# A change to a kernel

A Trainium2 kernel in raw Bass. Each change is traced through the code before it is run; then its result is given, and at the end why.

## The inputs

From the reference program:

~~~python
kernel_name = 'mk_flamingo_gated_d1_seqx_r4_d6c0cb'
~~~

The reference program's inputs, by name, type and shape:

~~~text
x: float32 [8, 256, 256]
ctx_1024: float32 [8, 120, 256]
mask_Bx1xS2_bk0: bool [8, 1, 120]
g_xattn: float32 [1]
g_ffn: float32 [1]
L0_xattn_W_out: float32 [256, 256]
L0_xattn_scale: float32 []
L0_xattn_log_C: float32 []
L0_ffn_W_gate: float32 [256, 8]
L0_ffn_W_in: float32 [8, 256, 1024]
L0_ffn_b_in: float32 [8, 1024]
L0_ffn_W_out: float32 [8, 1024, 256]
L0_ffn_b_out: float32 [8, 256]
~~~

## The kernel

This version passes the check below. Parts that the changes do not touch are left out, as marked.

~~~python
import math
from contextlib import ExitStack
import concourse.bass as bass
from concourse import mybir
def flamingo_layer(nc, x, keys_dram, vals_dram, mask_cols, scalars, wo_t, w_gate, w_in, b_in,
                   w_out, b_out, out):
    f32 = mybir.dt.float32
    f32r = mybir.dt.float32r
    bf16 = mybir.dt.bfloat16
    i32 = mybir.dt.int32
    u32 = mybir.dt.uint32
    u8 = mybir.dt.uint8
# ... lines 13 to 15 left out
    P = 128
    B, S, D = x.shape
    NK = vals_dram.shape[1]
    H = 16
    DH = D // H
    DC = D // P
    ST = S // P
    NT = B * ST
    TOK = B * S
    E = w_gate.shape[1]
    F = w_in.shape[2]
    FC = F // P
    TOPK = 2
# ... lines 29 to 32 left out
    ROWS = 32
    RG = P // ROWS
    PH = ROWS // DH
    SUMS = DC * PH * ST
    CH = H // DC
    AT_START = 18
    SLOT = 256
    SS = SLOT // P
# ... lines 41 to 46 stand in the diff
    EARLY = 2
    CLOSED = B - 3
    LOADS = [(0, ST), (ST, 2 * ST), (2 * ST, NT // 2), (NT // 2, NT)]
    HP = FC // 2
    slots_dram = nc.dram_tensor("slot_rows", (E * CAP, PAY), f32, kind="Internal").ap()
    with ExitStack() as stack:
        first_half = stack.enter_context(ExitStack())
        def sb(name, shape, dt=f32, until=stack):
            return until.enter_context(nc.sbuf_tensor(name, shape, dt))
        def sem(name):
            return stack.enter_context(nc.semaphore(name))
        def pair_of(make):
            return [make(0), make(1)]
        x_all = sb("x_all", [P, NT, D])
# ... lines 61 to 67 left out
        xn = sb("xn", [P, ST, D])
        bn1 = sb("bn1", [P, ST, 6])
        mv1 = sb("mv1", [P, ST, 2])
        ve1 = sb("ve1", [P, ST])
        rstd1 = sb("rstd1", [P, ST])
        bn2 = sb("bn2", [P, ST, 6])
        mv2 = sb("mv2", [P, ST, 2])
# ... lines 75 to 81 stand in the diff
        gap = sb("gap", [P, ST])
        euler = sb("euler", [P, ST])
        egap = sb("egap", [P, ST])
        den = sb("den", [P, ST])
        onehot = sb("onehot", [P, TOPK, ST, E])
        member = sb("member", [P, ST, E], bf16)
        base = sb("base", [P, ST, E])
# ... lines 89 to 95 stand in the diff
        tok_id = sb("tok_id", [P, NT])
        e_iota = sb("e_iota", [P, TOPK * ST, E])
        first_row = sb("first_row", [P, E])
        t_iota = sb("t_iota", [P, E, NB])
        filled = sb("filled", [P, E])
        more = sb("more", [P, E, NB])
# ... lines 102 to 105 left out
        plan = sb("plan", [1, 4 * E], i32)
        TOTAL = 2 * E - 1
        w_in_raw = pair_of(lambda i: sb(f"w_in_raw{i}", [P, DC, F]))
        w_out_raw = pair_of(lambda i: sb(f"w_out_raw{i}", [P, FC, D]))
        w_in_sb = [sb("w_in_sb0", [P, 2, DC, F], f32r)]
        w_out_sb = [sb("w_out_sb0", [P, 2, FC, D], f32r)]
        b_in_sb = sb("b_in_sb", [P, E, FC])
        b_in_now = pair_of(lambda i: sb(f"b_in_now{i}", [P, FC]))
        warm = sb("warm", [P, 1])
        b_out_sb = sb("b_out_sb", [P, E, D])
        pad = sb("pad", [P, SS, PAY])
        tail = sb("tail", [P, SS, PAY - D])
        second = sb("second", [P, SS])
        wdiff = sb("wdiff", [P, SS])
        wgt = sb("wgt", [P, SS])
        dest_f = sb("dest_f", [P, SS])
        dest_i = sb("dest_i", [P, SS], i32)
        probs = sb("probs", [NK, 2, H, S], until=first_half)
        keys_raw = sb("keys_raw", [P, B, DC * PH, NK], until=first_half)
        keys = pair_of(lambda i: sb(f"keys{i}", [P, 2, DC * PH, NK], f32r, until=first_half))
# ... lines 126 to 128 left out
        q_t = pair_of(lambda i: sb(f"q_t{i}", [P, 2, DC, S], f32r, until=first_half))
# ... lines 130 to 132 left out
        wo_sb = sb("wo_sb", [P, DC, D], until=first_half)
        first_half.close()
        w_in_sb.append(sb("w_in_sb1", [P, 2, DC, F], f32r))
        w_out_sb.append(sb("w_out_sb1", [P, 2, FC, D], f32r))
        xs = sb("xs", [P, SS, PAY])
        xs_t = sb("xs_t", [P, 2, DC, SLOT], f32r)
        hid = sb("hid", [P, FC, SLOT])
        hid_parts = sb("hid_parts", [P, 2, FC, SLOT], f32r)
        y_sb = sb("y_sb", [P, SS, D])
        b_wgt = sb("b_wgt", [P, SS, D])
        bank = stack.enter_context(nc.psum_tensor("bank", [P, 8, 512], f32))
        SC = bank[:, 0:4, :]
        TQ = bank[:, 4, :]
        AT = bank[:, 5, :]
        AV = bank[:, 6, :]
        SV = bank[:, 7, 0:P]
# ... lines 149 to 155 stand in the diff
        XT = bank[:, 4, :]
        YB = [bank[:, 6 + s, :] for s in range(SS)]
        def sems(*names):
            return [sem(n) for n in names]
        x_in = [sem(f"x_in{c}") for c in range(len(LOADS))]
        scal_in, mask_in, wo_in, wg_in, bias_in = sems("scal_in", "mask_in", "wo_in", "wg_in", "bias_in")
        keys_in = [sem(f"keys_in{b}") for b in range(B)]
        vals_in = [sem(f"vals_in{b}") for b in range(B)]
# ... lines 164 to 172 left out
        proj_done, x2_done, bn2_done, mv2_done, ve2_done, rstd2_done, xn2_done = sems(
            "proj_done", "x2_done", "bn2_done", "mv2_done", "ve2_done", "rstd2_done", "xn2_done")
        t2_done, xn2_t_done, gate_done, topv_done, topi_done, gap_done, egap_done = sems(
            "t2_done", "xn2_t_done", "gate_done", "topv_done", "topi_done", "gap_done", "egap_done")
        idx_done, w_done = sems("idx_done", "w_done")
        onehot_done, member_done, rank_done, base_done, rank_read, pos_done, picked_done, den_done = sems(
            "onehot_done", "member_done", "rank_done", "base_done", "rank_read", "pos_done", "picked_done",
# ... lines 180 to 186 stand in the diff
            "w_in_high", "w_out_high", "w_split", "second_out", "gelu_high", "gelu_full", "hid_low", "xs_high")
        b_in_done, xs_in, xs_free, tx_done, xs_t_done, h_done, y_done, y_sb_done = sems(
            "b_in_done", "xs_in", "xs_free", "tx_done", "xs_t_done", "h_done", "y_done", "y_sb_done")
        meta_step, b_wgt_done, y_sent = sems("meta_step", "b_wgt_done", "y_sent")
        front_out, closed, next_high, next_low = sems("front_out", "closed", "next_high", "next_low")
        x_view = x.rearrange("b (s p) d -> p (b s) d", p=P)
        slots_view = slots_dram.rearrange("(e t s p) w -> e t p s w", e=E, s=SS, p=P)
        sums_view = out[0:TOK, :].rearrange("(t p) d -> p t d", p=P)
        w_in_view = w_in.rearrange("e (c p) f -> e p c f", p=P)
# ... lines 196 to 201 stand in the diff
            row = eng.value_load(plan[0:1, bass.ds(e + 2 * E, 1)], min_val=0, max_val=(E - 1) * CAP + SLOT + TOK)
            eng.dma_start(slots_dram[bass.ds(row, SLOT), :].rearrange("(s p) w -> p s w", p=P), pad[:, :, :]
                          ).then_inc(done, 16)
        block = stack.enter_context(nc.Block())
        @block.sync
        def _(sp):
            def load_x(c):
                t0, t1 = LOADS[c]
                sp.dma_start(x_all[:, t0:t1, :], x_view[:, t0:t1, :]).then_inc(x_in[c], 16)
            def load_keys(b):
                sp.dma_start(keys_raw[:, b, :, :], keys_dram[b]).then_inc(keys_in[b], 16)
            def load_vals(b):
                sp.dma_start(vals[:, b, :, :], vals_dram[b]).then_inc(vals_in[b], 16)
# ... lines 215 to 229 left out
            sp.wait_ge(pad_done, 2 + SS)
            for e in range(EARLY):
                sp.dma_start(slots_view[e, 0], pad[:, :, :]).then_inc(front_out, 16)
            for e in range(1, E):
                sp.dma_start(slots_view[e, 2], pad[:, :, :]).then_inc(second_out, 16)
            def base_rows(b):
                sp.wait_ge(x2_done, b + 1)
# ... lines 237 to 244 stand in the diff
            base_rows(B - 2)
            sp.wait_ge(xs_free, 2)
            sp.dma_start(xs[:, :, :], slots_view[1, 0]).then_inc(xs_in, 16)
            base_rows(B - 1)
            sp.wait_ge(w_split, 1)
            sp.dma_start(w_in_raw[0][:, :, :], w_in_view[2]).then_inc(w_in_in[0], 16)
# ... lines 251 to 258 stand in the diff
                with sp.Fori(0, count) as t:
                    sp.wait_ge(pad_out, e * 16 + 16)
                    sp.wait_ge(xs_free, first + t + 1)
                    sp.dma_start(xs[:, :, :], slots_view[e, t + 1]).then_inc(xs_in, 16)
                return first
            def next_weights(e, i, first):
                sp.wait_ge(w_split, first + 1)
                sp.dma_start(w_in_raw[i][:, :, :], w_in_view[e + 2]).then_inc(w_in_in[i], 16)
                sp.dma_start(w_out_raw[i][:, :, :], w_out_view[e + 2]).then_inc(w_out_in[i], 16)
            def slots_then(e, i, weights=True, more=True):
                first = load_slots(e)
                if more:
                    end_with_pad(sp, e + 1, pad_out)
# ... lines 272 to 275 left out
            end_with_pad(sp, 2, pad_out)
            sp.wait_ge(next_low, 2 * DC)
            sp.dma_start(w_in_raw[1][:, :, :], w_in_view[3]).then_inc(w_in_in[1], 16)
            sp.dma_start(w_out_raw[1][:, :, :], w_out_view[3]).then_inc(w_out_in[1], 16)
            with sp.Fori(1, NPAIR - 1) as i:
# ... lines 281 to 284 left out
            total = sp.value_load(plan[0:1, TOTAL:TOTAL + 1], min_val=E, max_val=MAXT)
            sp.wait_ge(xs_free, total + 1)
            sp.dma_start(xs[:, :, :], slots_view[0, 0]).then_inc(xs_in, 16)
            sp.wait_ge(base_out, 16 * B)
        @block.gpsimd
        def _(pool):
# ... lines 291 to 300 left out
            def rstd(b, mv, ve, done_in, ve_done, r, done_out):
                pool.wait_ge(done_in, b + 1)
                pool.tensor_scalar(ve[:, :], mv[:, :, 1], EPS, None, ALU.add).then_inc(ve_done, 1)
                pool.wait_ge(ve_done, b + 1)
                pool.tensor_tensor(r[:, :], ve[:, :], minus_half[:, :], ALU.pow).then_inc(done_out, 1)
# ... lines 306 to 313 stand in the diff
                pool.tensor_copy(pay[i][:, :, D + 2], idx[:, 0, :])
                pool.tensor_copy(pay[i][:, :, D + 3], tok_id[:, b * ST:(b + 1) * ST])
                pool.wait_ge(w_done, b + 1)
                pool.tensor_tensor(pay[i][:, :, D + 1], pay[i][:, :, D], egap[:, :], ALU.mult).then_inc(pay_done, 1)
                pool.wait_ge(pay_done, b + 1)
                pool.wait_ge(slots_done, b + 1)
                for k in range(TOPK):
# ... lines 321 to 330 stand in the diff
                if 0 <= b - 1 < B:
                    rstd(b - 1, mv2, ve2, mv2_done, ve2_done, rstd2, rstd2_done)
                if 0 <= b - 2:
                    send(b - 2, b + 3 if b + 3 < B else None)
                elif b + 3 < B:
                    rstd(b + 3, mv1, ve1, mv1_done, ve1_done, rstd1, rstd1_done)
            rstd(0, mv1, ve1, mv1_done, ve1_done, rstd1, rstd1_done)
            rstd(1, mv1, ve1, mv1_done, ve1_done, rstd1, rstd1_done)
# ... lines 339 to 346 left out
            rstd(2, mv1, ve1, mv1_done, ve1_done, rstd1, rstd1_done)
# ... lines 348 to 360 left out
            pool.iota(tok_id[:, :], [[P, NT]], channel_multiplier=1, **iota)
            pool.iota(e_iota[:, :, :], [[0, TOPK * ST], [1, E]], channel_multiplier=0, **iota)
            pool.iota(t_iota[:, :, :], [[0, E], [SLOT, NB]], channel_multiplier=0, **iota
                      ).then_inc(consts_done, 1)
            pool.memset(pad[:, :, 0:D + 2], 0.0).then_inc(pad_done, 1)
            pool.memset(pad[:, :, D + 2:D + 3], -1.0).then_inc(pad_done, 1)
            for s in range(SS):
                pool.iota(pad[:, s, D + 3:D + 4], [[0, 1]], base=TOK + s * P, channel_multiplier=1,
                          allow_small_or_imprecise_dtypes=True).then_inc(pad_done, 1)
            step(1)
            pool.wait_ge(pad_done, 2 + SS)
            pool.dma_start(out[TOK:TOK + SLOT, :].rearrange("(s p) d -> p s d", p=P), pad[:, :, 0:D]
                           ).then_inc(y_sent, 16)
# ... lines 374 to 381 stand in the diff
                    if later(t, EARLY):
                        after = value(pool, t * SS + (s + 2))
                        pool.wait_ge(plan_done, 1)
                        pool.wait_ge(y_sb_done, after)
                    else:
                        pool.wait_ge(y_sb_done, t * SS + (s + 2))
                    pool.indirect_dma_start(
                        out=out, out_offset=bass.IndirectOffsetOnAxis(ap=dest_i[:, s:s + 1], axis=0),
                        in_=y_sb[:, s, :], in_offset=None, compute_op=ALU.add).then_inc(y_sent, 16)
            def expert(e):
                first = pool.value_load(plan[0:1, bass.ds(e, 1)], min_val=0, max_val=MAXT)
                end = pool.value_load(plan[0:1, bass.ds(e + E, 1)], min_val=1, max_val=MAXT)
# ... lines 394 to 401 left out
        def _(act):
# ... lines 403 to 411 left out
            def queries(b):
# ... lines 413 to 415 left out
                act.activation(q_t[b % 2][:, 0, :, :], TQ.rearrange("p (c q) -> p c q", c=DC), ACT.Copy
                               ).then_inc(q_high, 1)
            def keep_values(b):
# ... lines 419 to 421 left out
                act.activation(att_t[:, :, :], AV.rearrange("p (c q) -> p c q", c=DC), ACT.Copy).then_inc(av_kept, 1)
# ... lines 423 to 436 left out
            def xn2_turned(b):
                act.wait_ge(t2_done, b + 1)
                if b >= 1:
                    act.wait_ge(gate_done, b)
                act.activation(xn2_t[:, :, :], TQ.rearrange("p (c q) -> p c q", c=DC), ACT.Copy
# ... lines 442 to 480 left out
            act.activation(w_out_sb[1][:, 0, :, :], w_out_raw[1][:, :, :], ACT.Copy).then_inc(next_high, 1)
            act.activation(warm[:, :], scal2[:, 0:1], ACT.Gelu)
            def gelus(i, t, pairs):
                for m in pairs:
                    act.wait_ge(h_done, t * HP + (m + 1))
                    for out, done in ((hid_parts[:, 0], gelu_high), (hid, gelu_full)):
                        for k in range(2):
                            ins = act.activation(out[:, 2 * m + k, :], HB[m][:, k * SLOT:(k + 1) * SLOT],
                                                 ACT.Gelu, bias=b_in_now[i][:, 2 * m + k:2 * m + k + 1])
                        ins.then_inc(done, 1)
# ... lines 491 to 494 left out
            gelus(1, 1, range(HP))
            def expert(e, i):
                first = act.value_load(plan[0:1, bass.ds(e, 1)], min_val=0, max_val=MAXT)
                end = act.value_load(plan[0:1, bass.ds(e + E, 1)], min_val=1, max_val=MAXT)
                act.wait_ge(b_in_done, e + 1)
                with act.Fori(first, end) as t:
                    gelus(i, t, range(HP))
# ... lines 502 to 506 left out
        def _(dve):
            def rows(b, s):
                return x_all[:, b * ST + s, :]
            def stats(b, bn, mv, bnd, mvd):
                for s in range(ST):
                    ins = dve.bn_stats(bn[:, s, :], rows(b, s))
                ins.then_inc(bnd, 1)
                dve.wait_ge(bnd, b + 1)
                for s in range(ST):
                    ins = dve.bn_aggr(mv[:, s, :], bn[:, s, :])
                ins.then_inc(mvd, 1)
            def stats1(b):
                stats(b, bn1, mv1, bn1_done, mv1_done)
            def norm1(b):
                dve.wait_ge(rstd1_done, b + 1)
                if b >= 1:
                    dve.wait_ge(tq_done, b)
                for s in range(ST):
                    ins = dve.tensor_scalar(xn[:, s, :], rows(b, s), mv1[:, s, 0:1], rstd1[:, s:s + 1],
                                            ALU.subtract, ALU.mult)
                ins.then_inc(xn_done, 1)
            def split_keys(b):
                if b >= 2:
                    dve.wait_ge(sc_done, (b - 1) * DC)
                dve.wait_ge(keys_in[b], 16)
                dve.tensor_copy(keys[b % 2][:, 0, :, :], keys_raw[:, b, :, :]).then_inc(khi_done, 1)
                dve.wait_ge(khi_done, b + 1)
                dve.tensor_tensor(keys[b % 2][:, 1, :, :], keys_raw[:, b, :, :], keys[b % 2][:, 0, :, :], ALU.subtract
                                  ).then_inc(klo_done, 1)
            def low_query(b):
                dve.wait_ge(q_high, b + 1)
                dve.tensor_tensor(q_t[b % 2][:, 1, :, :], TQ.rearrange("p (c q) -> p c q", c=DC), q_t[b % 2][:, 0, :, :],
                                  ALU.subtract).then_inc(q_low, 1)
# ... lines 540 to 544 left out
            def attend(b):
                dve.wait_ge(av_kept, b + 1)
                dve.wait_ge(rb_done, b + 1)
                dve.tensor_tensor(att_t[:, :, :], att_t[:, :, :], RB.rearrange("p (c q) -> p c q", c=DC), ALU.mult
                                  ).then_inc(att_done, 1)
            def residual(b):
                dve.wait_ge(proj_done, b + 1)
                both = x_all[:, b * ST:(b + 1) * ST, :]
                dve.scalar_tensor_tensor(both, AT.rearrange("p (s d) -> p s d", s=ST), scal2[:, 2:3], both,
                                         ALU.mult, ALU.add).then_inc(x2_done, 1)
# ... lines 555 to 565 stand in the diff
                dve.wait_ge(gate_done, b + 1)
                after = b + 1
                gt = gate_bank(b)
                for s in range(ST):
                    ins = dve.max(top_v[:, s, :], gt[:, s, :])
                ins.then_inc(topv_done, 1)
                dve.wait_ge(topv_done, after)
                for s in range(ST):
                    ins = dve.max_index(top_i[:, s, :], top_v[:, s, :], gt[:, s, :])
                ins.then_inc(topi_done, 1)
# ... lines 576 to 581 left out
                dve.tensor_copy(idx[:, :, :].rearrange("p k s -> p s k"), top_i[:, :, 0:TOPK]).then_inc(idx_done, 1)
                dve.wait_ge(idx_done, after)
                dve.tensor_tensor(onehot[:, :, :, :].rearrange("p k s e -> p (k s) e"),
                                  idx[:, :, :].rearrange("p k s -> p (k s)").unsqueeze(2).to_broadcast([P, TOPK * ST, E]),
                                  e_iota[:, :, :], ALU.is_equal).then_inc(onehot_done, 1)
                dve.wait_ge(onehot_done, after)
# ... lines 588 to 594 stand in the diff
                dve.wait_ge(rank_done, after)
                if b == CLOSED:
                    dve.wait_ge(closed, 1)
                rk = rank_bank(b)
                in_tile = rk[:, 0:ST * E].rearrange("p (s e) -> p s e", s=ST)
                of_tile = rk[:, ST * E:2 * ST * E].rearrange("p (s e) -> p s e", s=ST)
# ... lines 601 to 606 left out
                dve.tensor_tensor(base[:, 0, :], base[:, 1, :], of_tile[:, 1, :], ALU.add).then_inc(rank_read, 1)
                dve.tensor_tensor(picked[:, :, :, :].rearrange("p k s e -> p k (s e)"),
                                  onehot[:, :, :, :].rearrange("p k s e -> p k (s e)"),
                                  pos[:, :, :].rearrange("p s e -> p (s e)").unsqueeze(1).to_broadcast([P, TOPK, ST * E]),
                                  ALU.mult).then_inc(picked_done, 1)
                dve.wait_ge(picked_done, after)
                dve.tensor_reduce(slot_f[:, :, :].rearrange("p k s -> p (k s)"),
                                  picked[:, :, :, :].rearrange("p k s e -> p (k s) e"), axis=AX.X, op=ALU.add
                                  ).then_inc(slot_done, 1)
                dve.wait_ge(slot_done, after)
                dve.tensor_copy(slot_i[i][:, :, :], slot_f[:, :, :]).then_inc(slots_done, 1)
                if after == CLOSED:
                    dve.wait_ge(rank_read, after)
                    dve.tensor_tensor(base[:, 0, 0:EARLY], base[:, 0, 0:EARLY], first_row[:, 0:EARLY], ALU.max
                                      ).then_inc(closed, 1)
            def b_in_of(e, i):
                dve.tensor_copy(b_in_now[i][:, :], b_in_sb[:, bass.ds(e, 1), :].squeeze(1)).then_inc(b_in_done, 1)
            def first_weights(b):
# ... lines 625 to 627 left out
                if b == 4:
                    dve.wait_ge(w_out_in[0], 16)
                    dve.tensor_copy(w_out_sb[0][:, 0, :, :], w_out_raw[0][:, :, :]).then_inc(w_out_high, 1)
# ... lines 631 to 634 left out
                if b == 7:
# ... lines 636 to 639 left out
                    for c in range(2):
                        half = slice(c * HP, (c + 1) * HP)
                        ins = dve.tensor_tensor(w_out_sb[0][:, 1, half, :], w_out_raw[0][:, half, :],
                                                w_out_sb[0][:, 0, half, :], ALU.subtract)
                    ins.then_inc(w_split, 1)
            def half_of_w_in(i, c):
                return [w[:, bass.ds(c, 1), :].squeeze(1) for w in (w_in_raw[i], w_in_sb[i][:, 0, :, :], w_in_sb[i][:, 1, :, :])]
            def half_of_w_out(i, c):
                return [w[:, bass.ds(c * HP, HP), :] for w in (w_out_raw[i], w_out_sb[i][:, 0, :, :], w_out_sb[i][:, 1, :, :])]
# ... lines 649 to 652 left out
            def low_w_in(i, c, t):
                raw, high, low = half_of_w_in(i, c)
                dve.wait_ge(hid_low, t * HP + 1)
                dve.tensor_tensor(low, raw, high, ALU.subtract)
            def high_w_out(i, c, n, t):
                raw, high, _ = half_of_w_out(i, c)
                dve.wait_ge(w_out_in[i], n * 16 + 16)
                dve.tensor_copy(high, raw)
            def low_w_out(i, c, t):
                raw, high, low = half_of_w_out(i, c)
                dve.wait_ge(hid_low, t * HP + 2)
# ... lines 664 to 675 stand in the diff
            dve.wait_ge(shift_done, 1)
            dve.tensor_scalar(shift[:, :], shift[:, :], 0.0, None, ALU.min).then_inc(shift_done, 1)
            dve.wait_ge(shift_done, 2)
# ... lines 679 to 684 stand in the diff
            stats1(2)
            def step(b):
                if 0 <= b - 1 < B:
                    invert(b - 1)
                if b + 1 < B:
                    split_keys(b + 1)
                if 0 <= b - 1 < B:
                    attend(b - 1)
                if 0 <= b - 2:
                    choose(b - 2)
                if b + 2 < B:
                    norm1(b + 2)
                if b + 1 < B:
                    low_query(b + 1)
# ... lines 699 to 707 left out
                if b + 3 < B:
                    stats1(b + 3)
            step(0)
            dve.wait_ge(scal_done, 2)
            dve.wait_ge(x_in[3], 16)
# ... lines 713 to 717 left out
            def link(ins):
                count[0] += 1
                ins.then_inc(route_step, 1)
                dve.wait_ge(route_step, count[0])
            def make_plan():
                dve.wait_ge(rank_read, B)
                link(dve.tensor_tensor(filled[:, :], base[:, 0, :], first_row[:, :], ALU.subtract))
                link(dve.tensor_tensor(more[:, :, :], filled[:, :].unsqueeze(2).to_broadcast([P, E, NB]),
                                       t_iota[:, :, :], ALU.is_gt))
                link(dve.tensor_reduce(n_tiles[:, :], more[:, :, :], axis=AX.X, op=ALU.add))
                link(dve.tensor_tensor(n_tiles[:, :], n_tiles[:, :], least[:, :], ALU.max))
                link(dve.tensor_tensor_scan(n_scan[:, :], ones[:, 0:E], n_tiles[:, :], float(EARLY), ALU.mult, ALU.add))
                link(dve.tensor_tensor(start[:, :], n_scan[:, :], n_tiles[:, :], ALU.subtract))
                dve.tensor_copy(plan[0:1, 0:E], start[0:1, :])
# ... lines 732 to 741 stand in the diff
                if later(t, 1):
                    dve.wait_ge(meta_step, 5 * t)
                dve.tensor_copy(tail[:, :, :], xs[:, :, D:PAY]).then_inc(xs_free, 1)
            def meta(e, t):
                dve.wait_ge(xs_free, t + 2)
                dve.tensor_scalar(second[:, :], tail[:, :, 2], e_iota[:, 0, bass.ds(e, 1)], None, ALU.not_equal
# ... lines 748 to 754 left out
            def low(m, t):
                dve.wait_ge(gelu_full, t * HP + (m + 1))
                dve.tensor_tensor(hid_parts[:, 1, 2 * m:2 * m + 2, :], hid[:, 2 * m:2 * m + 2, :],
                                  hid_parts[:, 0, 2 * m:2 * m + 2, :], ALU.subtract).then_inc(hid_low, 1)
            def rows_out(e, t, splits=False):
                dve.wait_ge(meta_step, 5 * t + 5)
                for s in range(SS):
                    ins = dve.tensor_scalar(b_wgt[:, s, :], b_out_sb[:, bass.ds(e, 1), :].squeeze(1),
                                            wgt[:, s:s + 1], None, ALU.mult)
                ins.then_inc(b_wgt_done, 1)
                dve.wait_ge(y_sent, t * (16 * SS) + 16)
                ins = dve.tensor_copy(dest_i[:, :], dest_f[:, :])
                if not splits:
                    ins.then_inc(w_split, 1)
                dve.wait_ge(b_wgt_done, t + 1)
                for s in range(SS):
                    dve.wait_ge(y_done, t * SS + (s + 1))
                    dve.scalar_tensor_tensor(y_sb[:, s, :], YB[s][:, 0:D], wgt[:, s:s + 1], b_wgt[:, s, :],
                                             ALU.mult, ALU.add).then_inc(y_sb_done, 1)
# ... lines 774 to 776 left out
                dve.tensor_tensor(w_in_sb[1][:, 1, c, :], w_in_raw[1][:, c, :], w_in_sb[1][:, 0, c, :], ALU.subtract
                                  ).then_inc(next_low, 1)
            def low_next_w_out(c):
                if c == 0:
                    dve.wait_ge(next_high, 2)
                half = slice(c * HP, (c + 1) * HP)
# ... lines 783 to 790 stand in the diff
            choose(last - 1)
            norm2(last)
            slots(last - 1)
# ... lines 794 to 804 stand in the diff
                low_next_w_out(c)
            rows_out(0, 0)
            meta(1, 1)
            for m in range(HP):
                low(m, 1)
            turned(2)
            keep_tail(2)
            rows_out(1, 1)
            def expert(e, i, n, more=True):
                first = dve.value_load(plan[0:1, bass.ds(e, 1)], min_val=0, max_val=MAXT)
                end = dve.value_load(plan[0:1, bass.ds(e + E, 1)], min_val=1, max_val=MAXT)
# ... lines 816 to 818 left out
                with dve.Fori(first, end) as t:
# ... lines 820 to 822 left out
                    low(0, t)
# ... lines 824 to 826 left out
                    low(1, t)
                    turned(t + 1)
                    low(2, t)
                    if more:
                        low_w_out(1 - i, half, t)
                    low(3, t)
# ... lines 833 to 841 left out
            dve.wait_ge(y_sent, total * (16 * SS) + 16)
            dve.memset(wgt[:, :], 0.0)
        @block.tensor
        def _(pe):
            def turn(dst, src):
                for s in range(ST):
                    for c in range(DC):
                        ins = pe.transpose(dst[:, c * S + s * P:c * S + (s + 1) * P], src[:, s, c * P:(c + 1) * P],
                                           ident[:, :])
                return ins
            def turn_queries(b):
# ... lines 853 to 857 left out
                turn(TQ, xn).then_inc(tq_done, 1)
            def scores(b, c):
                if c == 0:
                    pe.wait_ge(klo_done, b + 1)
                    pe.wait_ge(q_low, b + 1)
                if b * DC + c >= 1:
                    pe.wait_ge(tanh_done, b * DC + c)
                k, q = keys[b % 2], q_t[b % 2]
                for p in range(PH):
                    for k_part, q_part in PARTS:
                        for r in range(RG):
                            rows = slice(r * ROWS, (r + 1) * ROWS)
                            ins = pe.matmul(SC[0:NK, r, p * S:(p + 1) * S],
                                            k[rows, k_part, c * PH + p, :], q[rows, q_part, c, :],
                                            start=((k_part, q_part) == PARTS[0]), stop=((k_part, q_part) == PARTS[-1]))
                ins.then_inc(sc_done, 1)
            def values(b, c):
# ... lines 875 to 880 left out
                for p in range(PH):
                    for s in range(ST):
                        for r in range(RG):
                            h = (c * RG + r) * PH + p
                            v = (c * PH + p) * ST + s
                            ins = pe.matmul(SV[r * ROWS:(r + 1) * ROWS, :], ones_pad[:, v, :],
                                            probs[:, b % 2, h, s * P:(s + 1) * P], start=(v == 0), stop=(v == SUMS - 1))
                if c == DC - 1:
                    ins.then_inc(sums_done, 1)
                if c == 0 and b >= 1:
                    pe.wait_ge(av_kept, b)
                for p in range(PH):
                    for r in range(RG):
                        h = (c * RG + r) * PH + p
                        ins = pe.matmul(AV[r * ROWS:(r + 1) * ROWS, c * S:(c + 1) * S], vals[:, b, h, :],
                                        probs[:, b % 2, h, :], start=(p == 0), stop=(p == PH - 1))
                ins.then_inc(av_done, 1)
            def spread(b):
# ... lines 899 to 901 left out
                for c in range(DC):
                    for s in range(ST):
                        ins = pe.matmul(RB[:, c * S + s * P:c * S + (s + 1) * P], sel[:, c, s, :], inv_sum[:, :],
                                        start=True, stop=True)
                ins.then_inc(rb_done, 1)
            def project(b):
                pe.wait_ge(att_done, b + 1)
                if b == B - 1:
                    pe.wait_ge(rank_read, LATE)
                elif b >= 1:
                    pe.wait_ge(topi_done, b)
                for s in range(ST):
                    for c in range(DC):
                        ins = pe.matmul(AT[:, s * D:(s + 1) * D], att_t[:, c, s * P:(s + 1) * P], wo_sb[:, c, :],
                                        start=(c == 0), stop=(c == DC - 1))
                ins.then_inc(proj_done, 1)
            def turn_xn2(b):
                pe.wait_ge(xn2_done, b + 1)
# ... lines 920 to 933 stand in the diff
                    for c in range(DC):
                        ins = pe.matmul(gt[:, s, :], xn2_t[:, c, s * P:(s + 1) * P], wg_sb[:, c, :],
                                        start=(c == 0), stop=(c == DC - 1))
                ins.then_inc(gate_done, 1)
            def rank(b):
                pe.wait_ge(member_done, b + 1)
                if b < LATE:
# ... lines 941 to 945 left out
            def step(b):
                if b < B:
                    scores(b, 1)
                if 0 <= b - 1 < B:
                    spread(b - 1)
                if 0 <= b - 2:
                    gate(b - 2)
                if b + 1 < B:
                    turn_queries(b + 1)
                if 0 <= b - 1 < B:
# ... lines 956 to 965 stand in the diff
                    turn_xn2(b - 1)
            def keep_busy(n):
                for _ in range(n):
                    pe.matmul(AT[:, 0:P], ident[:, :], ident[:, :], start=True, stop=True)
            pe.wait_ge(ident_done, 1)
            keep_busy(AT_START)
            turn_queries(0)
            scores(0, 0)
# ... lines 974 to 980 left out
            def turn_slots(t):
                pe.wait_ge(xs_in, (t + 1) * 16)
                turn(XT if later(t, 1) else HB[HP - 1], xs).then_inc(tx_done, 1)
            def first_product(i, t, ms):
                for m in ms:
                    for c in range(DC):
                        for w_part, x_part in PARTS:
                            ins = pe.matmul(HB[m // 2][:, (m % 2) * SLOT:(m % 2 + 1) * SLOT],
                                            w_in_sb[i][:, w_part, c, m * P:(m + 1) * P], xs_t[:, x_part, c, :],
                                            start=(c == 0 and (w_part, x_part) == PARTS[0]),
# ... lines 991 to 1013 stand in the diff
            gate(last - 2)
            project(last - 1)
            values(last, 0)
            rank(last - 2)
            values(last, 1)
            pe.wait_ge(tanh_done, B * DC)
            turn_slots(0)
            spread(last)
            turn_xn2(last - 1)
            project(last)
            gate(last - 1)
# ... lines 1025 to 1027 left out
            rank(last - 1)
            first_product(0, 0, (3,))
            turn_xn2(last)
            first_product(0, 0, (4,))
            gate(last)
            first_product(0, 0, (5, 6))
            rank(last)
# ... lines 1035 to 1050 stand in the diff
                pe.wait_ge(plan_done, 1)
                with pe.Fori(first, end) as t:
                    if e >= 2:
                        pe.wait_ge(w_split, first + 1)
# ... lines 1055 to 1062 stand in the diff
            for e in range(E):
                first = expert(e, first)
_OUT = (8, 256, 256)
_PAD_ROWS = 256
def kernel(**inputs):
    import numpy as np
# ... lines 1069 to 1074 left out
    rows, ph = 32, 32 // dh
    rg, dc = p // rows, d // p
# ... lines 1077 to 1084 left out
    laid_out = {
        "x": a["x"],
        "keys_dram": keys.reshape(b, p, dc * ph, nk),
        "vals_dram": vals.reshape(b, nk, h, rows),
# ... lines 1089 to 1100 left out
    rows = _OUT[0] * _OUT[1]
    out = nc.dram_tensor("out", (rows + _PAD_ROWS, _OUT[2]), mybir.dt.float32, kind="ExternalOutput").ap()
    flamingo_layer(nc, out=out, **aps)
    r = run_bass_kernel_spmd(nc, [laid_out], core_ids=[0])
    return r.results[0]["out"][:rows].reshape(_OUT)
~~~

## The check

Each version is built for the chip and then run in the instruction-level simulator with its race detector on. The run must end, and the outputs must be finite and agree with the reference within bounds. A version can fail by a data race, a semaphore race, a deadlock, NaN or inf, wrong values, a read of memory that it has not written, or a refusal by the build. The simulator fills memory that was never written with NaN and refuses most reads of bytes that still belong to an earlier tile.

## Change 1, to the kernel above

~~~diff
--- before.py
+++ after.py
@@ -41,6 +41,7 @@
     LEAST = 2
     MAXT = TOPK * TOK // SLOT + LEAST * E
     PAY = D + 4
+    PAYS = 3
     NB = TOK // SLOT
     NPAIR = E // 2
     CAP = TOK + 2 * SLOT
@@ -75,7 +76,7 @@
         ve2 = sb("ve2", [P, ST])
         rstd2 = sb("rstd2", [P, ST])
         minus_half = sb("minus_half", [P, ST])
-        pay = pair_of(lambda i: sb(f"pay{i}", [P, ST, PAY]))
+        pay = [sb(f"pay{i}", [P, ST, PAY]) for i in range(PAYS)]
         top_v = sb("top_v", [P, ST, 8])
         top_i = sb("top_i", [P, ST, 8], u32)
         idx = sb("idx", [P, TOPK, ST])
@@ -89,7 +90,7 @@
         pos = sb("pos", [P, ST, E])
         picked = sb("picked", [P, TOPK, ST, E])
         slot_f = sb("slot_f", [P, TOPK, ST])
-        slot_i = pair_of(lambda i: sb(f"slot_i{i}", [P, TOPK, ST], i32))
+        slot_i = [sb(f"slot_i{i}", [P, TOPK, ST], i32) for i in range(PAYS)]
         ones = sb("ones", [P, P])
         tri = sb("tri", [P, P], bf16)
         all_ones = sb("all_ones", [P, P], bf16)
@@ -149,7 +150,7 @@
         RB = bank[:, 7, :]
         LATE = B - 2
         def rank_bank(b):
-            return AT if b < LATE else bank[:, 6 + b - LATE, :]
+            return AV if b == LATE else AT
         def gate_bank(b):
             return rank_bank(b)[:, 0:ST * E].rearrange("p (s e) -> p s e", s=ST)
         HB = [bank[:, i, :] for i in range(HP)]
@@ -180,7 +181,7 @@
             "den_done")
         slot_done, slots_done, route_step, plan_done, pad_out, base_out = sems(
             "slot_done", "slots_done", "route_step", "plan_done", "pad_out", "base_out")
-        sent = pair_of(lambda i: sem(f"sent{i}"))
+        sent = [sem(f"sent{i}") for i in range(PAYS)]
         w_in_in = pair_of(lambda i: sem(f"w_in_in{i}"))
         w_out_in = pair_of(lambda i: sem(f"w_out_in{i}"))
         w_in_high, w_out_high, w_split, second_out, gelu_high, gelu_full, hid_low, xs_high = sems(
@@ -196,6 +197,8 @@
         w_out_view = w_out.rearrange("e (c p) d -> e p c d", p=P)
         def value(eng, v):
             return eng.to_reg(v)
+        def sent_by(i, b):
+            return 16 * TOPK * ST * ((b + PAYS - 1 - i) // PAYS)
         def later(b, n):
             return type(b) is not int or b >= n
         def end_with_pad(eng, e, done):
@@ -237,8 +240,8 @@
                 sp.dma_start(sums_view[:, b * ST:(b + 1) * ST, :], x_all[:, b * ST:(b + 1) * ST, :]).then_inc(base_out, 16)
             for b in range(B - 2):
                 base_rows(b)
-            for i in range(2):
-                sp.wait_ge(sent[i], 16 * TOPK * ST * ((CLOSED + 1 - i) // 2))
+            for i in range(PAYS):
+                sp.wait_ge(sent[i], sent_by(i, CLOSED))
             sp.wait_ge(klo_done, B // 2)
             sp.wait_ge(xs_free, 1)
             sp.dma_start(xs[:, :, :], slots_view[0, 0]).then_inc(xs_in, 16)
@@ -251,8 +254,8 @@
             sp.dma_start(w_out_raw[0][:, :, :], w_out_view[2]).then_inc(w_out_in[0], 16)
             sp.wait_ge(plan_done, 1)
             end_with_pad(sp, 0, pad_out)
-            for i in range(2):
-                sp.wait_ge(sent[i], 16 * TOPK * NT // 2)
+            for i in range(PAYS):
+                sp.wait_ge(sent[i], sent_by(i, B))
             def load_slots(e):
                 first = sp.value_load(plan[0:1, bass.ds(e, 1)], min_val=0, max_val=MAXT)
                 count = sp.value_load(plan[0:1, bass.ds(e + 3 * E, 1)], min_val=1, max_val=NB)
@@ -306,8 +309,8 @@
             def choice(b):
                 pool.wait_ge(gap_done, b + 1)
                 pool.tensor_tensor(egap[:, :], euler[:, :], gap[:, :], ALU.pow).then_inc(egap_done, 1)
-            def send(b, between=None):
-                i = b % 2
+            def send(b, between=None, choose_next=False):
+                i = b % PAYS
                 pool.wait_ge(egap_done, b + 1)
                 pool.wait_ge(den_done, 2 * b + 2)
                 pool.tensor_scalar(pay[i][:, :, D], den[:, :], scal2[:, 3:4], None, ALU.mult).then_inc(w_done, 1)
@@ -321,10 +324,12 @@
                     for s in range(ST):
                         pool.indirect_dma_start(
                             out=slots_dram,
-                            out_offset=bass.IndirectOffsetOnAxis(ap=slot_i[b % 2][:, k, s:s + 1], axis=0),
-                            in_=pay[b % 2][:, s, :], in_offset=None).then_inc(sent[b % 2], 16)
+                            out_offset=bass.IndirectOffsetOnAxis(ap=slot_i[i][:, k, s:s + 1], axis=0),
+                            in_=pay[i][:, s, :], in_offset=None).then_inc(sent[i], 16)
                         if between is not None and k == 0 and s == 0:
                             rstd(between, mv1, ve1, mv1_done, ve1_done, rstd1, rstd1_done)
+                        if choose_next and k == 0 and s == ST - 1:
+                            choice(b + 1)
             def step(b):
                 if 0 <= b - 2:
                     choice(b - 2)
@@ -374,8 +379,12 @@
             pool.wait_ge(front_out, 16 * EARLY)
             step(2)
             pool.wait_ge(second_out, 16 * (E - 1))
-            for b in range(3, B + 2):
+            for b in range(3, B):
                 step(b)
+            rstd(B - 1, mv2, ve2, mv2_done, ve2_done, rstd2, rstd2_done)
+            choice(B - 2)
+            send(B - 2, choose_next=True)
+            send(B - 1)
             pool.wait_ge(base_out, 16 * B)
             def results(t):
                 for s in range(SS):
@@ -555,11 +564,11 @@
                 dve.wait_ge(x2_done, b + 1)
                 stats(b, bn2, mv2, bn2_done, mv2_done)
             def norm2(b):
-                if b >= 2:
-                    dve.wait_ge(sent[b % 2], (b // 2) * (16 * TOPK * ST))
+                if b >= PAYS:
+                    dve.wait_ge(sent[b % PAYS], sent_by(b % PAYS, b))
                 dve.wait_ge(rstd2_done, b + 1)
                 for s in range(ST):
-                    ins = dve.tensor_scalar(pay[b % 2][:, s, 0:D], rows(b, s), mv2[:, s, 0:1], rstd2[:, s:s + 1],
+                    ins = dve.tensor_scalar(pay[b % PAYS][:, s, 0:D], rows(b, s), mv2[:, s, 0:1], rstd2[:, s:s + 1],
                                             ALU.subtract, ALU.mult)
                 ins.then_inc(xn2_done, 1)
             def choose(b):
@@ -588,7 +597,7 @@
                 dve.tensor_tensor(member[:, :, :], onehot[:, 0, :, :], onehot[:, 1, :, :], ALU.add
                                   ).then_inc(member_done, 1)
             def slots(b):
-                i = b % 2
+                i = b % PAYS
                 dve.wait_ge(egap_done, b + 1)
                 dve.tensor_scalar(den[:, :], egap[:, :], 1.0, None, ALU.add).then_inc(den_done, 1)
                 after = b + 1
@@ -664,12 +673,6 @@
                 dve.tensor_tensor(low, raw, high, ALU.subtract).then_inc(w_split, 1)
             dve.wait_ge(x_in[0], 16)
             stats1(0)
-            norm1(0)
-            split_keys(0)
-            low_query(0)
-            dve.wait_ge(x_in[1], 16)
-            stats1(1)
-            norm1(1)
             dve.wait_ge(c_done, 1)
             dve.tensor_scalar(shift[:, :], scal2[:, 1:2], -1.0, EXP_ROOM, ALU.mult, ALU.add
                               ).then_inc(shift_done, 1)
@@ -679,6 +682,12 @@
             dve.wait_ge(mask_in, 16)
             dve.tensor_scalar(key_bias[:, :], mask_u8[:, :], MASKED, shift[0:NK, :], ALU.mult, ALU.add
                               ).then_inc(shift_done, 1)
+            norm1(0)
+            split_keys(0)
+            low_query(0)
+            dve.wait_ge(x_in[1], 16)
+            stats1(1)
+            norm1(1)
             dve.memset(tail[:, :, :], 0.0).then_inc(xs_free, 1)
             dve.memset(wgt[:, :], 0.0).then_inc(y_sb_done, 1)
             dve.wait_ge(x_in[2], 16)
@@ -732,10 +741,12 @@
                 dve.tensor_copy(plan[0:1, E:2 * E], n_scan[0:1, :])
                 dve.tensor_copy(plan[0:1, 2 * E:3 * E], base[0:1, 0, :])
                 dve.tensor_copy(plan[0:1, 3 * E:4 * E], n_tiles[0:1, :]).then_inc(plan_done, 1)
-            def turned(t):
+            def turned(t, between=None):
                 dve.wait_ge(tx_done, t + 1)
                 turned_x = (XT if later(t, 1) else HB[HP - 1]).rearrange("p (c q) -> p c q", c=DC)
                 dve.tensor_copy(xs_t[:, 0, :, :], turned_x).then_inc(xs_high, 1)
+                if between is not None:
+                    attend(between)
                 dve.wait_ge(xs_high, t + 1)
                 dve.tensor_tensor(xs_t[:, 1, :, :], turned_x, xs_t[:, 0, :, :], ALU.subtract).then_inc(xs_t_done, 1)
             def keep_tail(t):
@@ -783,8 +794,7 @@
                 dve.tensor_tensor(w_out_sb[1][:, 1, half, :], w_out_raw[1][:, half, :], w_out_sb[1][:, 0, half, :],
                                   ALU.subtract).then_inc(next_low, 1)
             last = B - 1
-            turned(0)
-            attend(last)
+            turned(0, between=last)
             keep_tail(0)
             low_next_w_in(0)
             residual(last)
@@ -794,11 +804,12 @@
             low(0, 0)
             meta(0, 0)
             choose(last)
+            low(1, 0)
             slots(last)
+            low(2, 0)
             turned(1)
+            low(3, 0)
             keep_tail(1)
-            for m in range(1, HP):
-                low(m, 0)
             low_next_w_in(1)
             make_plan()
             for c in range(2):
@@ -920,14 +931,14 @@
                 pe.wait_ge(q_low, min(b + 3, B))
                 if b >= 1:
                     pe.wait_ge(xn2_t_done, b)
-                turn(TQ, pay[b % 2]).then_inc(t2_done, 1)
+                turn(TQ, pay[b % PAYS]).then_inc(t2_done, 1)
             def gate(b):
                 pe.wait_ge(xn2_t_done, b + 1)
                 if b == LATE:
                     pe.wait_ge(av_kept, B)
-                if b < LATE:
+                else:
                     pe.wait_ge(x2_done, b + 1)
-                    if b >= 1:
+                    if 1 <= b < LATE:
                         pe.wait_ge(rank_read, b)
                 gt = gate_bank(b)
                 for s in range(ST):
@@ -956,10 +967,10 @@
                     project(b - 1)
                 if b < B:
                     values(b, 0)
+                if b + 1 < B:
+                    scores(b + 1, 0)
                 if 0 <= b - 2:
                     rank(b - 2)
-                if b + 1 < B:
-                    scores(b + 1, 0)
                 if b < B:
                     values(b, 1)
                 if 0 <= b - 1 < B:
@@ -991,23 +1002,30 @@
                                             stop=(c == DC - 1 and (w_part, x_part) == PARTS[-1]))
                     if m % 2:
                         ins.then_inc(h_done, 1)
-            def second_product_high(i, t):
-                pe.wait_ge(y_sb_done, t * SS + 1)
+            def high_rows(i, t, s, ms):
+                if ms[0] == 0:
+                    pe.wait_ge(y_sb_done, t * SS + (s + 1))
+                for m in ms:
+                    if m % 2 == 0 and s == 0:
+                        pe.wait_ge(gelu_high, t * HP + (m // 2 + 1))
+                    for w_part in range(2):
+                        pe.matmul(YB[s][:, 0:D], hid_parts[:, 0, m, s * P:(s + 1) * P],
+                                  w_out_sb[i][:, w_part, m, :], start=(m == 0 and w_part == 0), stop=False)
+            def low_rows(i, t, s):
                 for m in range(FC):
-                    if m % 2 == 0:
-                        pe.wait_ge(gelu_high, t * HP + (m // 2 + 1))
-                    for s in range(SS):
-                        for w_part in range(2):
-                            pe.matmul(YB[s][:, 0:D], hid_parts[:, 0, m, s * P:(s + 1) * P],
-                                      w_out_sb[i][:, w_part, m, :], start=(m == 0 and w_part == 0), stop=False)
-            def second_product_low(i, t):
-                for s in range(SS):
-                    for m in range(FC):
-                        if m % 2 == 0 and s == 0:
-                            pe.wait_ge(hid_low, t * HP + (m // 2 + 1))
-                        ins = pe.matmul(YB[s][:, 0:D], hid_parts[:, 1, m, s * P:(s + 1) * P],
-                                        w_out_sb[i][:, 0, m, :], start=False, stop=(m == FC - 1))
-                    ins.then_inc(y_done, 1)
+                    if m % 2 == 0 and s == 0:
+                        pe.wait_ge(hid_low, t * HP + (m // 2 + 1))
+                    ins = pe.matmul(YB[s][:, 0:D], hid_parts[:, 1, m, s * P:(s + 1) * P],
+                                    w_out_sb[i][:, 0, m, :], start=False, stop=(m == FC - 1))
+                ins.then_inc(y_done, 1)
+            def second_product(i, t, turn_next=None):
+                high_rows(i, t, 0, range(FC))
+                high_rows(i, t, 1, range(HP))
+                if turn_next is not None:
+                    turn_slots(turn_next)
+                low_rows(i, t, 0)
+                high_rows(i, t, 1, range(HP, FC))
+                low_rows(i, t, 1)
             last = B - 1
             scores(last, 1)
             spread(last - 1)
@@ -1035,16 +1053,13 @@
             first_product(0, 0, (7,))
             pe.wait_ge(xn2_t_done, B)
             turn_slots(1)
-            pe.wait_ge(rank_read, B)
-            second_product_high(0, 0)
-            second_product_low(0, 0)
+            pe.wait_ge(rank_read, LATE + 1)
+            second_product(0, 0)
             pe.wait_ge(xs_t_done, 2)
             pe.wait_ge(next_low, DC)
             first_product(1, 1, range(FC))
             pe.wait_ge(next_low, 2 * DC)
-            second_product_high(1, 1)
-            turn_slots(2)
-            second_product_low(1, 1)
+            second_product(1, 1, turn_next=2)
             def expert(e, first):
                 i = e % 2
                 end = pe.value_load(plan[0:1, E + e:E + e + 1], min_val=1, max_val=MAXT)
@@ -1055,8 +1070,7 @@
                     pe.wait_ge(xs_t_done, t + 1)
                     first_product(i, t, range(FC))
                     turn_slots(t + 1)
-                    second_product_high(i, t)
-                    second_product_low(i, t)
+                    second_product(i, t)
                 return end
             pe.wait_ge(plan_done, 1)
             first = EARLY
~~~

### Trace

1. Hunks in order.
- PAYS = 3 is added; `pay`, `slot_i` and `sent` go from two to three copies, and `sent_by` counts their DMAs.
- `rank_bank`: batch 6 uses AV (bank 6), and batch 7 moves from bank 7 to AT (bank 5).
- SP waits on `sent` use `sent_by`.
- Pool `send` uses `b % PAYS` and may call `choice(b + 1)`; the last Pool steps are unrolled.
- `norm2`, `slots` and `turn_xn2` index with PAYS.
- DVE: `norm1(0)` to `norm1(1)` move behind the shift and key_bias work.
- `turned` may hold `attend`; the `low(1..3, 0)` calls are spread out.
- PE: `gate` waits on x2_done for batch 7; `scores(b + 1, 0)` goes before `rank(b - 2)`.
- PE: the second product is split into `high_rows` and `low_rows`; the wait before it becomes `rank_read, LATE + 1`; `turn_slots(2)` moves inside.

2. Is `sent_by` the right count? With B = 8, TOPK = 2 and ST = 2, one batch adds 64. `sent_by(0, 3)` is 64 * (5 // 3) = 64, for batch 0. `sent_by(0, 6)` is 128, for batches 0 and 3. `sent_by(2, 5)` is 64 * (5 // 3) = 64, for batch 2. `sent_by(0, 8)` is 192, `sent_by(1, 8)` is 192 and `sent_by(2, 8)` is 128, which totals 512 = 16 * 2 * 16. Each wait asks for all DMAs issued so far on its semaphore, and the next batch with that index cannot be sent before `norm2` has passed its own wait. The partial-count hazard that the Trainium skill's DMA page warns of (two DMAs in flight sharing one semaphore) is therefore avoided.

3. Could bank 5 collide for batch 7? `project(last)` writes AT after `pe.wait_ge(rank_read, LATE)`, which is 6, so rank(5) has been read by then. `gate(7)` then waits for `x2_done, b + 1` = 8, and residual(7) is the reader of AT. rank(7) waits for member_done 8, which follows the reads of gate(7) in DVE's chain. Bank 6 carries gate(6) after `av_kept, B`, and YB[0] in bank 6 is first written after rank_read 7, when rank(6) has been read. Bank 7 now holds only RB and SV before YB[1]; attend(7) must have read RB before att_done 8, on which project(last) waits. No conflict appears in these lines.

4. Does the unrolled Pool tail disturb `egap`? `choice(7)` writes egap after send(6) has waited for `pay_done` 7, which closes Pool's own read, and for `den_done` 14, which comes after slots(6) read egap. It waits for gap_done 8 from choose(last), and DVE gets there after slots(6) without needing the rest of send(6) in the printed lines. Lines 576 to 581 of choose are left out. `rstd(7)` comes before `choice(6)`; it needs stats of residual(7), which nothing printed ties to choice(6).

5. Does DVE's moved opening block anything? The wait `c_done, 1` now precedes stats1(1). Pool does rstd(0) and then rstd(1), and rstd(1) needs mv1_done 2. If c_done came from Pool behind rstd(1) there would be a cycle, but the increment of c_done is left out, so this stays open.

6. Do the spread `low` calls wait for work that PE has issued? low(1, 0) needs gelu_full 2, hence h_done 2, from m = 3. PE issues that before turn_xn2(last), with no dependence on low. low(2, 0) needs m = 5, issued before rank(last). low(3, 0) needs m = 7, issued before turn_slots(1). For turned(1), turn_slots(1) needs xs_in 32, which SP loads after xs_free 2 from keep_tail(0). The printed part is consistent, although the ACT order in lines 491 to 494 is left out.

7. Now the new second product at (i, t) = (0, 0), where SS = 2. The old code waited once, `pe.wait_ge(y_sb_done, t * SS + 1)`. The new code has `if ms[0] == 0: pe.wait_ge(y_sb_done, t * SS + (s + 1))`.

 The semaphore starts with `dve.memset(wgt[:, :], 0.0).then_inc(y_sb_done, 1)`, value 1. Each row block in rows_out adds 1 after its `scalar_tensor_tensor`. The value on entry to tile t is thus 1 + 2t. Pool's `pool.wait_ge(y_sb_done, t * SS + (s + 2))` agrees: block 0 of tile 0 is ready at 2.

 - `high_rows(0, 0, 0, range(FC))`: ms[0] is 0, the wait is for 1, and it passes.
 - `high_rows(0, 0, 1, range(HP))`: ms[0] is 0, s is 1, and the wait is for 2.

 Who can raise y_sb_done to 2?

8. The raise to 2 is rows_out(0, 0) at s = 0, behind `dve.wait_ge(y_done, t * SS + (s + 1))`, that is y_done 1. y_done is incremented only at the end of `low_rows`. `second_product` issues `low_rows(i, t, 0)` after `high_rows(i, t, 1, range(HP))`. So PE waits for y_sb_done 2, DVE waits for y_done 1, and the matmuls that would give y_done 1 stand behind PE's wait in the same stream.

 Could an unseen increment fill the gap? A start value of 2 would let Pool's wait for 2 pass before y_sb block 0 existed, so the printed waits fix the start at 1. The passing version's wait for 1 at t = 0 fits that too.

9. Does it depend on the tile? For t = 1 the value on entry would be 3 and the wait 4; in the expert loop it is 2t + 1 against 2t + 2. The same circle stands for every tile, but the run never gets past t = 0. Pool's results(0) also waits for y_sb_done 2, and SP's later loads stop behind weights and xs_free.

10. The remaining place is `turn_slots(2)` inside second_product(1, 1). It needs xs_in 48, released by xs_free 3 from keep_tail(1), and bank 4 is free after xs_t_done 2. It would be sound if it were reached.

11. Weighing. The three-deep payload buffers, the bank move and the Pool tail hold in the printed lines. c_done is open, and would also be a hang. The wait on y_sb_done for s = 1 is certain on every schedule: PE waits for a row block whose own low product it has yet to issue. No earlier data race was found. The forecast is that the run stops in second_product(0, 0) with PE and DVE waiting on each other.

Verdict before the run: it deadlocks (chance of passing: 3 in 100).

### Result

The version deadlocked.

~~~text
DeadlockException: Deadlock detected!
simulate(): machine quiescent with 64 timeline(s) still parked — deadlock:
  core 0 I-1091: parked on SemWait { wait: SyncWait { sync_type: semaphore, id: 205, ant_name: Some("h_done"), wait_mode: sem_ge_imm, wait_value: Some(5), wait_reg: None }, receive_overhead_ns: 8 }
  core 0 I-1849: parked on SemWait { wait: SyncWait { sync_type: semaphore, id: 206, ant_name: Some("y_done"), wait_mode: sem_ge_imm, wait_value: Some(1), wait_reg: None }, receive_overhead_ns: 7 }
[cut]
~~~

## Trying a fix

Steps 7 and 8 found it. DVE is parked on y_done 1 in rows_out(0, 0), ACT on h_done 5 for tile 1; PE's line is likely in the cut part. Entry value t * SS + 1 already frees both blocks, so both waits should use it.

~~~diff
--- before.py
+++ after.py
@@ -1005,5 +1005,5 @@
             def high_rows(i, t, s, ms):
                 if ms[0] == 0:
-                    pe.wait_ge(y_sb_done, t * SS + (s + 1))
+                    pe.wait_ge(y_sb_done, t * SS + 1)
                 for m in ms:
                     if m % 2 == 0 and s == 0:
~~~

Tile t enters with y_sb_done able to reach 2t + 1 through earlier rows_out calls alone, so neither wait needs y_done of its own tile. That count also closes DVE's reads of both banks, as in the passing version. DVE had already reached rows_out(0, 0), so c_done and the Pool choices it consumed were not blocking. The remaining risk is a later fault in turn_slots(2) or in a payload race that the deadlock hid; it weighs little. Chance of passing: 88 in 100.

The patched version passed the check.

The run confirms that the deadlock is gone in the simulator; the patched version was not run on a chip. The patch cures it and adds no order: block 0's wait is the one that change 1 and the former code already had, and block 1's wait asks for a count that PE has already waited for. For t of at least 1, block 0 would need only `t * SS`; that looser wait was in neither version. "That count also closes DVE's reads of both banks" holds only for t of at least 1. At t = 0 the count comes from the memset, and the earlier reads are closed by `rank_read` 7 for bank 6 and `att_done` 8 for bank 7. "through earlier rows_out calls alone" is false: the `wgt` memset supplies the first 1.

## Why change 1 failed

The rule comes from the code: a wait must not need, directly or through another engine, an increment that stands behind that wait in its own stream. The former code waited once, for t * SS + 1, before both row blocks, so no wait depended on the tile's own output. The Trainium skill's page on debugging hangs names unsatisfiable semaphore waits as a cause. The circle lies in the order of the PE and DVE streams and needs no special timing, so a chip would hang too (not run).

The trace in hindsight. The forecast was right, by the right cause. Steps 7 and 8 decided it. Recounted: the `sent_by` totals 192 + 192 + 128 = 512, and the entry values 1 and 3 against waits 2 and 4. In step 2, "all DMAs issued so far" is too broad for SP's first waits, on `sent_by(i, CLOSED)`: they count batches 0 to 4, and batch 5 may already be in flight on `sent[2]`. They are still safe, because `norm2(5)` waits for batch 2's full 64 before batch 5 can be sent, as the rest of that sentence says. Step 5 left `c_done` open because its increment is left out; the patched version keeps that DVE order, so it causes no hang in the simulator. Steps 4 and 6 also touch left-out lines, and the pass met no fault there in the simulator. Step 9's remark on SP's later loads rests partly on left-out lines.

To carry over. When one wait before two interleaved output blocks is split per block, recount each threshold against the increments available before that block's own result is issued; it must cover the previous tile's read of that bank, and it may ask for more only where that does not depend on work still behind the wait.
